# A change to a kernel

A Trainium2 kernel in raw Bass. Each change is traced through the code before it is run; then its result is given, and at the end why.

## The inputs

From the reference program:

~~~python
kernel_name = 'mk_flamingo_gated_d2_seqx_r4_9e6c19'
~~~

The reference program's inputs, by name, type and shape:

~~~text
x: float32 [4, 512, 256]
ctx_2048: float32 [4, 512, 512]
g_xattn: float32 [2]
g_ffn: float32 [2]
L0_xattn_w_qkv: float32 [768, 256]
L0_xattn_w_proj: float32 [256, 256]
L0_xattn_b_proj: float32 [256]
L0_ffn_Win: float32 [256, 64]
L0_ffn_bin_: float32 [64]
L0_ffn_W1: float32 [64, 16]
L0_ffn_b1: float32 [64, 16]
L0_ffn_W2: float32 [64, 16]
L0_ffn_b2: float32 [64]
L0_ffn_Wout: float32 [64, 256]
L0_ffn_bout: float32 [256]
L1_xattn_Wq: float32 [256, 1024]
L1_xattn_Wkv: float32 [512, 2048]
L1_xattn_null_kv: float32 [2, 64]
L1_xattn_Wout: float32 [1024, 256]
L1_xattn_ln_scale: float32 [256]
L1_xattn_ln_bias: float32 [256]
L1_ffn_Wg: float32 [256, 8]
L1_ffn_bg: float32 [8]
L1_ffn_W1: float32 [8, 256, 1024]
L1_ffn_W2: float32 [8, 1024, 256]
L1_ffn_W3: float32 [8, 256, 1024]
~~~

## The kernel

This version passes the check below. Parts that the changes do not touch are left out, as marked.

~~~python
from contextlib import ExitStack
import concourse.bass as bass
from concourse import mybir
F32 = mybir.dt.float32
F32R = mybir.dt.float32r
U32 = mybir.dt.uint32
ALU = mybir.AluOpType
ACT = mybir.ActivationFunctionType
AX_X = mybir.AxisListType.X
P = 128
BANK = 512
LN_EPS = 1e-5
# ... lines 13 to 15 left out
class Shapes:
    def __init__(self, x, ctx, w_win, w_router, moe_w1, null_kv, wq1):
        self.B, self.N, self.D = x.shape
        self.M, self.C = ctx.shape[1], ctx.shape[2]
        self.TT = self.N // P
        self.T = self.B * self.TT
# ... lines 22 to 33 left out
class Norm:
# ... lines 35 to 37 left out
    def statistics(self, dve, rows, eps):
        for _ in self.statistics_steps(dve, rows, eps):
            pass
    def statistics_steps(self, dve, rows, eps):
        nc, n = self.nc, self.tiles
        dve.drain()
        for t in range(n):
            nc.vector.bn_stats(self.stats[:, t, :], rows(t))
        yield
        dve.drain()
        for t in range(n):
            nc.vector.bn_aggr(self.mv[:, t, :], self.stats[:, t, :])
        dve.drain()
        var, guess, half, tmp = (self.work[:, i, 0:n] for i in range(4))
        nc.vector.tensor_scalar(var, self.mv[:, 0:n, 1], 1.0, eps, ALU.mult, ALU.add)
        dve.drain()
        nc.vector.tensor_scalar(tmp.bitcast(U32), var.bitcast(U32), 1, None, ALU.logical_shift_right)
        nc.vector.tensor_scalar(half, var, -0.5, None, ALU.mult)
        dve.drain()
        nc.vector.tensor_scalar(guess.bitcast(U32), tmp.bitcast(U32), -1.0, float(RSQRT_MAGIC), ALU.mult, ALU.add)
        yield
        dve.drain()
        for _ in range(self.STEPS):
            nc.vector.tensor_tensor(tmp, guess, guess, ALU.mult)
            dve.drain()
            nc.vector.tensor_tensor(tmp, tmp, half, ALU.mult)
            dve.drain()
            nc.vector.scalar_tensor_tensor(out=guess, in0=tmp, scalar=1.5, in1=guess, op0=ALU.add, op1=ALU.mult)
            dve.drain()
        self.rstd = guess
        yield
    def apply(self, out, row, t):
        return self.nc.vector.tensor_scalar(out, row, self.mv[:, t, 0:1], self.work[:, 1, t:t + 1],
                                            ALU.subtract, ALU.mult)
def norm_rows(dve, norm, x, out, b, tiles, with_statistics=True):
    if with_statistics:
        norm.statistics(dve, lambda t: x[:, b * tiles + t, :], LN_EPS)
    for t in range(tiles):
        last = norm.apply(out[:, b * tiles + t, :], x[:, b * tiles + t, :], t)
    return last
def layer0(nc, s, g, bank, wide, dram):
    T, H, DH, N, D, B = s.TT, s.H, s.DH0, s.N, s.D, s.B
    ST = 64
    M_ROW = 2 * DH
    LAST = slice(M_ROW + 1, M_ROW + 1 + DH)
    HQ = 4
    QUADS = H // HQ
    NQ = B * QUADS
    SLOTS = 3
    KT = s.KT0
    NCTX = KT - T
    SCALE = float(DH) ** -0.5
    PT_RING = 6
    MAXES = HQ * T * 2
# ... lines 92 to 123 stand in the diff
    slots.update({(TAIL, 1, c): ("oT", B - 1, c) for c in range(2)})
    slots.update({(TAIL, 2, h): ("out", B - 1, h) for h in range(2)})
    slots.update({(TAIL, 3, c): ("xT2", B - 1, c) for c in range(2)})
    slots[TAIL, 4, 0] = ("sin", B - 1)
    slots.update({(TAIL, 5, h): ("ffn", B - 1, h) for h in range(2)})
    def read_by_dve(fill):
        return fill[0] in ("tok", "out", "ffn")
# ... lines 131 to 137 stand in the diff
            fill_bank[slots[at]] = START_BANKS[n % len(START_BANKS)]
        elif at[0] == TAIL:
            fill_bank[slots[at]] = TAIL_BANKS[n % len(TAIL_BANKS)]
        else:
            fill_bank[slots[at]] = MISC
        fill_before[slots[at]] = user.get(fill_bank[slots[at]])
        user[fill_bank[slots[at]]] = slots[at]
    first_users = {}
    for at in sorted(slots):
        if at[0] < 0:
            first_users[fill_bank[slots[at]]] = slots[at]
    with ExitStack() as ctx:
        def sb(name, shape, dt=F32):
            return ctx.enter_context(nc.sbuf_tensor("l0_" + name, shape, dt))
        def sem(name):
            return ctx.enter_context(nc.semaphore("l0_" + name))
        w_qkv = sb("w_qkv", [P, s.DC, 3 * D])
        w_proj = sb("w_proj", [P, s.DC, D])
        b_proj = sb("b_proj", [P, D])
        w_in = sb("w_in", [P, s.DC, P])
        w_out = sb("w_out", [P, D])
        b_out = sb("b_out", [P, D])
        b_in = sb("b_in", [P, 1])
        w1 = sb("w1", [P, 8])
        b1 = sb("b1", [P, 8])
        w2 = sb("w2", [P, 8])
        b2 = sb("b2", [P, 1])
        gates_raw = sb("gates_raw", [P, 4])
        raw = sb("raw", [P, T + KT, D])
        v_raw = sb("v_raw", [P, KT, D])
        xn = sb("xn", [P, T, D])
        xT = sb("xT", [P, s.DC, N])
        ffn_xn = sb("ffn_xn", [P, T, D])
        ffn_xT = sb("ffn_xT", [P, s.DC, N])
        q_stack = sb("q_stack", [P, T, HQ, ST])
        k_stack = sb("k_stack", [P, KT, HQ, ST])
        kT = sb("kT", [P, SLOTS, 2, KT * P], F32R)
        qT = sb("qT", [P, SLOTS, HQ, N], F32R)
        v_ones = sb("v_ones", [P, SLOTS, KT, HQ, 2 * DH])
        max_cols = sb("max_cols", [P, T, P])
        tile_max = sb("tile_max", [P, 2, T, HQ, 2])
# ... lines 179 to 187 left out
        norm = Norm(nc, T, sb("stats", [P, T, 6]), sb("mv", [P, T, 2]), sb("work", [P, 4, T]))
        norm_ffn = Norm(nc, T, sb("ffn_stats", [P, T, 6]), sb("ffn_mv", [P, T, 2]), sb("ffn_work", [P, 4, T]))
        q_raw, k_raw = raw[:, 0:T, :], raw[:, T:T + KT, :]
        gates_loaded = sem("gates_loaded")
        gates_ready = sem("gates_ready")
        biases_loaded = sem("biases_loaded")
        biases_ready = sem("biases_ready")
        qkv_loaded = sem("qkv_loaded")
        loaded = sem("weights_loaded")
        x_loaded = [sem(f"x_loaded_{b}") for b in range(B)]
        ctx_k_loaded = sem("ctx_k_loaded")
        ctx_v_loaded = sem("ctx_v_loaded")
        filled = sem("constants_filled")
        xn_ready = sem("xn_ready")
        k_rounded = sem("k_rounded")
        k_dup = sem("k_dup")
        q_rounded = sem("q_rounded")
        q_dup = sem("q_dup")
        v_ready = sem("v_ready")
        misc_psum = sem("misc_psum")
        misc_act = sem("misc_read_act")
        misc_dve = sem("misc_read_dve")
        max_psum = sem("max_psum")
        max_read = sem("max_read")
        negmax = sem("negmax")
        rows_dve = sem("rows_dve")
        s_psum = sem("s_psum")
        exp_done = sem("exp_done")
        pv_done = sem("pv_done")
        pv_copied = sem("pv_copied")
        bias_added = sem("bias_added")
        xn2_ready = sem("xn2_ready")
        unit_ready = sem("unit_ready")
        unit_used = sem("unit_used")
        def tokens(b):
            return g["x"][:, b * T:(b + 1) * T, :]
        def heads_of(src, quad):
            return src[:, :, quad * HQ * DH:(quad + 1) * HQ * DH].rearrange("p t (h d) -> p t h d", h=HQ)
        def maxes(q, kt):
            first = MAXES * q + 4 * kt + MAX_AHEAD
            return [m for m in range(first, first + 4) if 0 <= m < MAXES * NQ]
# ... lines 229 to 234 stand in the diff
        with nc.Block() as block:
            @block.sync
            def _(sp):
                def load_tokens(b):
                    sp.dma_start(tokens(b), dram["x"][b].rearrange("(t p) n -> p t n", p=P)).then_inc(x_loaded[b], 16)
                def load_keys(b):
                    sp.dma_start(k_raw[:, 0:NCTX, :], dram["ctx"][b][:, 0:D].rearrange("(t p) n -> p t n", p=P)
                                 ).then_inc(ctx_k_loaded, 16)
                def load_values(b):
                    sp.dma_start(v_raw[:, 0:NCTX, :], dram["ctx"][b][:, D:2 * D].rearrange("(t p) n -> p t n", p=P)
                                 ).then_inc(ctx_v_loaded, 16)
                load_tokens(0)
                sp.dma_start(w_qkv[:], dram["w_qkvT"].rearrange("(c p) n -> p c n", p=P)).then_inc(qkv_loaded, 16)
                load_keys(0)
                load_values(0)
                sp.dma_start(b_proj[:], dram["b_proj"].partition_broadcast(P)).then_inc(biases_loaded, 16)
                sp.dma_start(b_out[:], dram["b_out"].partition_broadcast(P)).then_inc(biases_loaded, 16)
                for b in range(1, B):
                    load_tokens(b)
                sp.dma_start(w_proj[:], dram["w_projT"].rearrange("(c p) n -> p c n", p=P)).then_inc(loaded, 16)
                for half in range(2):
                    sp.dma_start(w_in[:, :, half * s.FM:(half + 1) * s.FM],
                                 dram["w_in"].rearrange("(c p) n -> p c n", p=P)).then_inc(loaded, 16)
                    rows = slice(half * s.FM, (half + 1) * s.FM)
                    sp.dma_start(w_out[rows, :], dram["w_out"]).then_inc(loaded, 16)
                    sp.dma_start(b_in[rows, :], dram["b_in"].unsqueeze(1)).then_inc(loaded, 16)
                    for dst, src in ((w1, "w1"), (b1, "b1"), (w2, "w2")):
                        sp.dma_start(dst[rows, :], dram[src][:, 8 * half:8 * half + 8]).then_inc(loaded, 16)
                sp.wait_ge(filled, 1)
                sp.dma_start(b2[0:s.FM, :], dram["b2"].unsqueeze(1)).then_inc(loaded, 16)
                for b in range(1, B):
                    sp.wait_ge(k_dup, b * QUADS)
                    load_keys(b)
                    sp.wait_ge(v_ready, b * QUADS)
                    load_values(b)
            @block.tensor
            def _(pe):
                def wait_read(fill):
                    pe.wait_ge(misc_dve if read_by_dve(fill) else misc_act, read_no[fill])
                    if fill[0] == "max":
                        pe.wait_ge(rows_dve, fill[1] + 1)
                def max_scores(m):
                    q, h, t, half = max_of(m)
                    if m % MAXES == 0:
# ... lines 279 to 296 stand in the diff
                    for i in range(2):
                        last = nc.tensor.matmul(bank(2 * (n % 2) + i), kT[:, q % SLOTS, c, kt * P:(kt + 1) * P],
                                                qT[:, q % SLOTS, 2 * c + i, :], start=True, stop=True)
                    last.then_inc(s_psum, 1)
                def weigh_values(q, kt):
                    n = 2 * (q * KT + kt)
                    pe.wait_ge(exp_done, n + 2)
                    if kt == 0:
                        pe.wait_ge(v_ready, q + 1)
                        if q >= 1:
                            pe.wait_ge(pv_copied, q)
                        else:
                            wait_read(first_users[O_BANK])
                    for j in range(HQ):
                        last = nc.tensor.matmul(bank(O_BANK)[32 * j:32 * j + 32, :], v_ones[:, q % SLOTS, kt, j, :],
                                                probs[:, (n + j // 2) % PT_RING, j % 2, :],
                                                start=(kt == 0), stop=(kt == KT - 1), tile_position=(0, 32 * j),
                                                skip_group_check=True)
                    last.then_inc(pv_done, 1)
                def transposes(out, sources):
                    for i, src in enumerate(sources):
                        last = nc.tensor.transpose(out[:, i * P:(i + 1) * P], src, g["ident"][:])
                    return last
                def fill(at):
                    if at not in slots:
                        return
                    what = slots[at]
                    kind, (x, y) = what[0], (what[1:] + (0,))[0:2]
                    out = bank(fill_bank[what])
                    if fill_before[what] is not None:
                        wait_read(fill_before[what])
                    if kind == "k":
                        if y == 0:
                            pe.wait_ge(filled, 1)
                            pe.wait_ge(k_dup, x + 1)
                        last = transposes(out, [k_stack[:, 2 * y + k, 2 * c:2 * c + 2, :].rearrange("p h r -> p (h r)")
                                                for c in range(2) for k in range(2)])
                    elif kind == "q":
                        if y == 0:
                            pe.wait_ge(q_dup, x + 1)
# ... lines 337 to 344 left out
                    elif kind == "xT":
# ... lines 346 to 348 left out
                    elif kind == "qk":
                        if y == 0:
                            pe.wait_ge(misc_act, read_no["xT", x, s.DC - 1])
                            if x == 0:
                                pe.wait_ge(qkv_loaded, 16)
                        for c in range(s.DC):
                            last = nc.tensor.matmul(out, xT[:, c, y * P:(y + 1) * P], w_qkv[:, c, 0:2 * D],
                                                    start=(c == 0), stop=(c == s.DC - 1))
                    elif kind == "v":
                        for t in range(2):
                            for c in range(s.DC):
                                last = nc.tensor.matmul(out[:, t * D:(t + 1) * D], xT[:, c, (2 * y + t) * P:(2 * y + t + 1) * P],
# ... lines 361 to 374 left out
                    elif kind == "xT2":
                        pe.wait_ge(xn2_ready, (x + 1) * T)
                        last = transposes(out, [ffn_xn[:, t, y * P:(y + 1) * P] for t in range(T)])
                    elif kind == "sin":
                        pe.wait_ge(misc_act, read_no["xT2", x, s.DC - 1])
# ... lines 380 to 404 left out
                weigh_values(NQ - 1, KT - 1)
                pe.wait_ge(exp_done, 2 * NQ * KT)
                pe.wait_ge(max_read, MAXES * NQ)
# ... lines 408 to 411 left out
            def _(act):
# ... lines 413 to 418 left out
                def keep_sums(q):
# ... lines 420 to 422 left out
                    nc.scalar.activation(pv[:], bank(O_BANK), ACT.Copy).then_inc(pv_copied, 1)
                def read_fill(at):
# ... lines 425 to 430 left out
                    if kind == "k":
                        if x >= SLOTS and y == 0:
                            act.wait_ge(s_psum, 2 * KT * (x - SLOTS + 1))
                        last = nc.scalar.activation(kT[:, x % SLOTS, :, 2 * y * P:2 * (y + 1) * P],
                                                    src.rearrange("p (c n) -> p c n", c=2), ACT.Copy)
                    elif kind == "q":
                        if x == 0 and y == 0:
                            act.wait_ge(filled, 1)
                        for i in range(2):
                            rows = slice(i * ST, (i + 1) * ST)
                            last = nc.scalar.activation(qT[rows, x % SLOTS, 2 * y + i, :], src[rows, :], ACT.Copy)
                    elif kind == "max":
                        for h in range(2):
                            row = row_of(h)
                            last = nc.scalar.activation(qT[row:row + 1, x % SLOTS, h, :], src[32 * h:32 * h + 1, :], ACT.Copy)
                    elif kind == "xT":
                        last = nc.scalar.activation(xT[:, y, :], src, ACT.Copy)
                    elif kind == "qk":
# ... lines 449 to 460 left out
                    elif kind == "xT2":
# ... lines 462 to 467 left out
                def unit(b, i):
                    k = 8 * b + i
                    if i == 0:
                        act.wait_ge(misc_act, read_no["sin", b])
# ... lines 472 to 475 left out
                for i in range(2):
                    for j, name in enumerate(("g_xattn", "g_ffn")):
# ... lines 478 to 481 left out
                for q, kt in steps:
# ... lines 483 to 490 left out
                    for i, at in enumerate(UNIT_AT):
                        if b >= 1 and at == (r, kt):
                            unit(b - 1, i)
                keep_sums(NQ - 1)
                for at in sorted(slots):
                    if at[0] == TAIL:
                        read_fill(at)
                        if slots[at][0] == "sin":
                            for i in range(8):
                                unit(B - 1, i)
            @block.gpsimd
            def _(pool):
                def add_bias(b, bias, n):
# ... lines 504 to 506 left out
                        pool.wait_ge(misc_dve, read_no["out", b, 1])
                    for t in range(T):
                        nc.gpsimd.tensor_tensor(x_bias[:, t, :], tokens(b)[:, t, :], bias[:], ALU.add).then_inc(bias_added, 1)
                nc.gpsimd.memset(g["ident"][:], 0.0)
                nc.gpsimd.memset(b2[:], 0.0)
                pool.drain()
                nc.gpsimd.affine_select(out=g["ident"][:], in_=g["ident"][:], compare_op=ALU.not_equal, fill=1.0,
                                        base=0, pattern=[[-1, P]], channel_multiplier=1)
                nc.gpsimd.memset(max_cols[:], 0.0)
                nc.gpsimd.memset(qT[:].bitcast(F32), 0.0).then_inc(filled, 1)
                nc.gpsimd.memset(v_ones[:], 1.0)
                pool.drain()
                for q in range(NQ + 1):
                    b, r = divmod(q - 2, QUADS)
                    if q < NQ:
                        quad = q % QUADS
                        pool.wait_ge(q_rounded, q + 1)
                        nc.gpsimd.tensor_copy(q_stack[:, :, :, DH:2 * DH], q_stack[:, :, :, 0:DH])
                        nc.gpsimd.tensor_tensor(q_stack[:, :, :, LAST], heads_of(q_raw, quad), q_stack[:, :, :, 0:DH],
                                                ALU.subtract).then_inc(q_dup, 1)
                        pool.wait_ge(k_rounded, q + 1)
                        nc.gpsimd.tensor_copy(k_stack[:, :, :, LAST], k_stack[:, :, :, 0:DH])
                        nc.gpsimd.tensor_tensor(k_stack[:, :, :, DH:2 * DH], heads_of(k_raw, quad), k_stack[:, :, :, 0:DH],
                                                ALU.subtract).then_inc(k_dup, 1)
                        if quad == 0:
                            pool.wait_ge(ctx_v_loaded, 16 * (q // QUADS + 1))
                            pool.wait_ge(misc_act, read_no["v", q // QUADS, 1])
                        if q >= SLOTS:
                            pool.wait_ge(pv_done, KT * (q - SLOTS + 1))
                        nc.gpsimd.tensor_copy(v_ones[:, q % SLOTS, :, :, 0:DH], heads_of(v_raw, quad)).then_inc(v_ready, 1)
                    if q == 0:
                        pool.wait_ge(biases_ready, 1)
                    if b >= 1 and r == 0:
                        add_bias(b - 1, b_proj, 0)
                    if b >= 1 and r == 1:
                        add_bias(b - 1, b_out, 1)
                add_bias(B - 1, b_proj, 0)
                add_bias(B - 1, b_out, 1)
            @block.vector
            def _(dve):
# ... lines 547 to 553 stand in the diff
                    dve.drain()
                    nc.vector.tensor_reduce(out=max_cols[:, :, 0:P:32].bitcast(F32R), in_=tile_max[:, q % 2],
                                            axis=AX_X, op=ALU.max, negate=True).then_inc(negmax, 1)
                def place_rows(q):
                    fill = ("max", q)
                    dve.wait_ge(misc_psum, fill_no[fill] + 1)
                    for h in range(2, HQ):
                        row = row_of(h)
                        last = nc.vector.tensor_copy(qT[row:row + 1, q % SLOTS, h, :],
                                                     bank(fill_bank[fill])[32 * h:32 * h + 1, :])
                    last.then_inc(rows_dve, 1)
                def round_keys(q):
                    b, quad = divmod(q, QUADS)
                    if quad == 0:
                        dve.wait_ge(ctx_k_loaded, 16 * (b + 1))
                        dve.wait_ge(misc_act, read_no["qk", b, T - 1])
                    if q >= 1:
                        dve.wait_ge(misc_psum, fill_no["k", q - 1, 3] + 1)
                    nc.vector.tensor_copy(k_stack[:, :, :, 0:DH].bitcast(F32R), heads_of(k_raw, quad)).then_inc(k_rounded, 1)
                def round_queries(q):
                    b, quad = divmod(q, QUADS)
                    if quad == 0:
                        dve.wait_ge(misc_act, read_no["qk", b, T - 1])
                    if q >= 1:
                        dve.wait_ge(misc_psum, fill_no["q", q - 1, 1] + 1)
                    nc.vector.tensor_copy(q_stack[:, :, :, 0:DH].bitcast(F32R), heads_of(q_raw, quad)).then_inc(q_rounded, 1)
                def normalize(q):
                    b, quad = divmod(q, QUADS)
                    fill = ("tok", q)
                    if b >= 1 and quad == 0:
                        dve.wait_ge(misc_psum, fill_no["oT", b - 1, s.DC - 1] + 1)
                    dve.wait_ge(misc_psum, fill_no[fill] + 1)
                    o = bank(fill_bank[fill]).rearrange("p (t j d) -> p t j d", t=T, j=HQ)
                    nc.vector.reciprocal(recip[:], o[:, :, :, DH])
                    dve.drain()
                    for t in range(T):
                        last = nc.vector.tensor_tensor(o_tok[:, t, HQ * quad:HQ * (quad + 1), :], o[:, t, :, 0:DH],
                                                       recip[:, t, :].unsqueeze(2).to_broadcast([P, HQ, DH]), ALU.mult)
                    last.then_inc(misc_dve, 1)
                def add_result(kind, b, h, gate, n):
                    fill = (kind, b, h)
                    dve.wait_ge(misc_psum, fill_no[fill] + 1)
                    dve.wait_ge(bias_added, (2 * b + n) * T + 2 * h + 2)
                    for t in range(2):
                        x_t = tokens(b)[:, 2 * h + t, :]
                        last = nc.vector.scalar_tensor_tensor(out=x_t, in0=bank(fill_bank[fill])[:, t * D:(t + 1) * D],
                                                              scalar=gate, in1=x_bias[:, 2 * h + t, :], op0=ALU.mult,
                                                              op1=ALU.add)
                    last.then_inc(misc_dve, 1)
                def add_attention(b, h):
                    add_result("out", b, h, g["gates"][:, 0:1], 0)
                def add_ffn(b, h):
                    add_result("ffn", b, h, g["gates"][:, 1:2], 1)
                def norm_tokens(b):
                    for t in range(T):
                        norm.apply(xn[:, t, :], tokens(b)[:, t, :], t).then_inc(xn_ready, 1)
                def norm_rows2(b):
                    for t in range(T):
                        norm_ffn.apply(ffn_xn[:, t, :], tokens(b)[:, t, :], t).then_inc(xn2_ready, 1)
                def weigh_unit(b, i):
                    k = 8 * b + i
                    dve.wait_ge(unit_ready, k + 1)
                    if i == 0:
                        if b >= 1:
                            dve.wait_ge(misc_psum, fill_no["ffn", b - 1, 1] + 1)
                        else:
                            dve.wait_ge(loaded, 16 * 14)
                        nc.vector.tensor_scalar(gated[:], units[:, 0, :], w2[:, 0:1], b2[:, 0:1], ALU.mult,
                                                ALU.add).then_inc(unit_used, 1)
                    else:
                        dve.drain()
                        nc.vector.scalar_tensor_tensor(out=gated[:], in0=units[:, i % 2, :], scalar=w2[:, i:i + 1],
                                                       in1=gated[:], op0=ALU.mult, op1=ALU.add).then_inc(unit_used, 1)
                chain = {}
                def piece(q, kt):
                    b, r = divmod(q, QUADS)
                    if kt == 2 and q >= 1:
# ... lines 631 to 648 stand in the diff
                            chain["ffn"] = norm_ffn.statistics_steps(dve, lambda t: tokens(b - 1)[:, t, :], LN_EPS)
                        if kt in (0, 1, 3):
                            next(chain["ffn"])
                        if kt == 4:
                            norm_rows2(b - 1)
                    for i, at in enumerate(UNIT_AT):
                        if b >= 1 and at == (r, kt):
# ... lines 656 to 663 stand in the diff
                for _ in norm.statistics_steps(dve, lambda t: tokens(0)[:, t, :], LN_EPS):
                    pass
                norm_tokens(0)
                nc.vector.memset(k_stack[:], 0.0)
                nc.vector.memset(q_stack[:], 0.0)
                dve.drain()
                nc.vector.memset(k_stack[:, :, :, M_ROW:M_ROW + 1], 1.0)
                dve.wait_ge(gates_ready, 1)
                dve.wait_ge(biases_loaded, 32)
                nc.vector.tensor_scalar(b_proj[:], b_proj[:], g["gates"][:, 0:1], None, ALU.mult)
                nc.vector.tensor_scalar(b_out[:], b_out[:], g["gates"][:, 1:2], None, ALU.mult).then_inc(biases_ready, 1)
                for q, kt in steps:
                    ahead = maxes(q, kt)
                    for m in ahead[0:3]:
                        take_max(m)
                    piece(q, kt)
                    for m in ahead[3:4]:
                        take_max(m)
                    late_piece(q, kt)
                normalize(NQ - 1)
                for h in range(2):
                    add_attention(B - 1, h)
                for _ in norm_ffn.statistics_steps(dve, lambda t: tokens(B - 1)[:, t, :], LN_EPS):
                    pass
                norm_rows2(B - 1)
                for i in range(8):
                    weigh_unit(B - 1, i)
                for h in range(2):
                    add_ffn(B - 1, h)
def layer1(nc, s, g, bank, wide, dram):
    T, H, DH, N, D = s.TT, s.H, s.DH1, s.N, s.D
    PAIRS = H // 2
    KT = s.KT1
    SCALE = float(DH) ** -0.5
    GROUPS = s.B * PAIRS
    LAST = PAIRS - 1
    MISC, O_BANK = 7, 6
    O_RING = PAIRS + 2
    ident, x_resid, gates, routed = g["ident"], g["x"], g["gates"], g["routed"][:, :, 0:s.D]
    slots = {}
    for i in range(-3, GROUPS):
# ... lines 705 to 719 left out
        if b + 1 < s.B and p == 5:
            late = {c: ("xT", b + 1, c) for c in range(s.DC)}
        if b + 1 < s.B and p == 6:
            late = {0: ("null", b + 1), 1: ("v", b + 1, 0, 0)}
        if b + 1 < s.B and p == 7:
            late = {y: ("v", b + 1, 0, 1 + y) for y in range(2)}
        if b + 1 == s.B and p == 7:
            late[0] = ("null_probs", b)
        slots.update({(i, 3, y): fill for y, fill in late.items()})
    def read_by_dve(fill):
        return fill[0] in ("k", "null") or fill[0] == "xT" and fill[2] == 1
    fills = [slots[at] for at in sorted(slots)]
    fill_no = {fill: n for n, fill in enumerate(fills)}
    read_no = {fill: sum(read_by_dve(f) == read_by_dve(fill) for f in fills[:n + 1]) for n, fill in enumerate(fills)}
    with ExitStack() as ctx:
        def sb(name, shape, dt=F32):
            return ctx.enter_context(nc.sbuf_tensor("l1_" + name, shape, dt))
        def sem(name):
            return ctx.enter_context(nc.semaphore(name))
# ... lines 739 to 750 left out
        xT = sb("xT", [P, s.DC, N])
# ... lines 752 to 769 left out
        norm = Norm(nc, T, stats, mv, work)
# ... lines 771 to 800 left out
        def tokens(b):
            return x_resid[:, b * T:(b + 1) * T, :]
# ... lines 803 to 807 left out
        with nc.Block() as block:
            @block.sync
            def _(sp):
# ... lines 811 to 817 left out
                for b in range(1, s.B):
# ... lines 819 to 821 left out
            def _(pe):
# ... lines 823 to 834 left out
                def project_queries(i):
# ... lines 836 to 838 left out
                    for c in range(s.DC):
                        last = nc.tensor.matmul(bank(MISC), wq[:, c, p * P:(p + 1) * P], xT[:, c, :],
                                                start=(c == 0), stop=(c == s.DC - 1))
                    return last
                def project_keys(i, chunks):
# ... lines 844 to 848 left out
                    for c in chunks:
                        last = nc.tensor.matmul(bank(MISC), wk[:, c, p * P:(p + 1) * P], ctxT[:, c, :],
                                                start=(c == 0), stop=(c == s.CC - 1))
                    return last
                def values(b, half, kt):
                    if b == 0 and half == 0 and kt == 0:
                        pe.wait_ge(wv_loaded, 16)
                    for c in range(s.CC):
                        last = nc.tensor.matmul(bank(MISC), ctxT[:, c, kt * P:(kt + 1) * P],
                                                wv[:, c, half * BANK:(half + 1) * BANK],
                                                start=(c == 0), stop=(c == s.CC - 1))
                    return last
                def transpose_tokens(b, c):
                    pe.wait_ge(xn_ready, (b + 1) * T)
                    for t in range(T):
                        last = nc.tensor.transpose(bank(MISC)[:, t * P:(t + 1) * P], rows[:, t, c * P:(c + 1) * P], ident[:])
                    return last
                def null_scores(b):
                    if b == 0:
                        pe.wait_ge(w_null_ready, 1)
                    for t in range(T):
                        for c in range(s.DC):
                            last = nc.tensor.matmul(bank(MISC)[:, t * H:(t + 1) * H], xT[:, c, t * P:(t + 1) * P],
                                                    w_null[:, c, :], start=(c == 0), stop=(c == s.DC - 1))
                    return last
                def null_values():
                    pe.wait_ge(wo_loaded, 16)
                    pe.wait_ge(null_v_ready, 1)
                    for p in range(PAIRS):
                        last = nc.tensor.matmul(bank(MISC)[:, 0:D], null_v_cols[:, p * P:(p + 1) * P], wo[:, p, :],
                                                start=(p == 0), stop=(p == PAIRS - 1))
                    return last
                def transpose_null(b):
                    pe.wait_ge(null_cols_ready, b + 1)
                    for t in range(T):
                        last = nc.tensor.transpose(bank(MISC)[:, t * P:(t + 1) * P], null_cols[:, t, :], ident[:])
# ... lines 885 to 889 left out
                def fill(at):
# ... lines 891 to 905 left out
                    elif kind == "xT":
# ... lines 907 to 913 left out
                    else:
                        if rest[1] == 0:
                            pe.wait_ge(o_read, (rest[0] + 1) * PAIRS)
                        last = project_output(bank(MISC)[:, 0:D], *rest)
# ... lines 918 to 929 left out
                def weigh_values(i, kt):
# ... lines 931 to 937 left out
                    for j in range(2):
                        h = 2 * p + j
                        last = nc.tensor.matmul(bank(O_BANK)[j * DH:(j + 1) * DH, :], v_sb[:, kt, h * DH:(h + 1) * DH],
# ... lines 941 to 960 left out
                pe.wait_ge(misc_act, read_no["null_probs", s.B - 1])
                for t in range(T):
                    project_output(bank(t)[:, 0:D], s.B - 1, t).then_inc(out_psum, 1)
            @block.scalar
            def _(act):
# ... lines 966 to 982 left out
                def read_fill(at):
# ... lines 984 to 988 left out
                    if kind == "q":
# ... lines 990 to 992 left out
                        last = nc.scalar.activation(q_sb[:, i % 2, :], bank(MISC), ACT.Copy)
                    elif kind == "v":
                        b, half, kt = rest
                        if b >= 1:
                            act.wait_ge(pv_done, KT * PAIRS * b - (KT * PAIRS // 2 if half == 0 else 0))
                        last = nc.scalar.activation(v_sb[:, kt, half * BANK:(half + 1) * BANK], bank(MISC), ACT.Copy)
                    elif kind == "xT":
                        last = nc.scalar.activation(xT[:, rest[1], :], bank(MISC), ACT.Copy)
                    elif kind == "w_null_v":
                        last = nc.scalar.activation(w_null_v[:], bank(MISC)[:, 0:D], ACT.Copy)
                    elif kind == "null_probs":
                        last = nc.scalar.activation(null_pT[:], bank(MISC), ACT.Copy)
                    else:
                        last = nc.scalar.activation(rows[:, rest[1], :], bank(MISC)[:, 0:D], ACT.Copy)
# ... lines 1007 to 1014 left out
                def keep_result(i):
# ... lines 1016 to 1019 left out
                    nc.scalar.activation(oT[:, i % O_RING, :], bank(O_BANK), ACT.Copy).then_inc(o_read, 1)
# ... lines 1021 to 1032 left out
            def _(pool):
                nc.gpsimd.memset(null_cols[:], 0.0).then_inc(filled, 1)
                def add_bias(b):
                    x_b = tokens(b)
# ... lines 1037 to 1045 left out
                for b in range(s.B):
# ... lines 1047 to 1049 left out
                scale_output(s.B - 1)
            @block.vector
            def _(dve):
                def maxima(i, t):
                    n = i * T + t
                    dve.wait_ge(s_psum, n + 1)
                    nc.vector.reduce_max(row_max[:, t, :], wide(2 * (t % 2)).rearrange("p (j m) -> p j m", j=2), AX_X)
# ... lines 1057 to 1070 left out
                def read_fill(at):
# ... lines 1072 to 1076 left out
                    if kind == "k":
# ... lines 1078 to 1080 left out
                        last = nc.vector.tensor_copy(k_sb[:, i % 2, :], bank(MISC))
                    elif kind == "xT":
                        last = nc.vector.tensor_copy(xT[:, rest[1], :], bank(MISC))
                    else:
                        b = rest[0]
                        last = nc.vector.tensor_scalar(s_null[:, b % 2], bank(MISC)[:, 0:T * H].rearrange(
                            "p (t h) -> p t h", t=T), -SCALE, None, ALU.mult)
                    last.then_inc(misc_dve, 1)
                def token_statistics(b):
                    return norm.statistics_steps(dve, lambda t: tokens(b)[:, t, :], LN_EPS)
                def output_statistics(source):
                    return norm_out.statistics_steps(dve, source, LN_OUT_EPS)
                def norm_tokens(b, some):
                    for t in some:
                        norm.apply(rows[:, t, :], tokens(b)[:, t, :], t).then_inc(xn_ready, 1)
                def route_tokens(b, some):
                    for t in some:
                        norm.apply(routed[:, b * T + t, :], tokens(b)[:, t, :], t)
# ... lines 1099 to 1101 left out
                def add_output(b, some):
                    for t in some:
                        dve.wait_ge(bias_added, b * T + t + 1)
                        dve.wait_ge(scaled, b * T + t + 1)
                        nc.vector.tensor_tensor(tokens(b)[:, t, :], tokens(b)[:, t, :], rows[:, t, :], ALU.add)
# ... lines 1107 to 1117 left out
                def prepare_w_null():
                    dve.wait_ge(wq_loaded, 16)
                    dve.wait_ge(small_loaded, 16 * 5)
                    for c in range(s.DC):
# ... lines 1122 to 1124 left out
                        last = nc.vector.reduce_sum(w_null[:, c, :], w_null_tmp, AX_X)
                        dve.drain()
                    last.then_inc(w_null_ready, 1)
                def prepare_null_v():
                    dve.wait_ge(misc_psum, last_fill("xT", 0, 1))
# ... lines 1130 to 1137 left out
                def extra(b, p, r):
# ... lines 1139 to 1147 left out
                    if b + 1 < s.B:
                        if at == (1, 0):
                            steps["tokens"] = token_statistics(b + 1)
                        if p == 1 and r < 3:
                            next(steps["tokens"])
# ... lines 1153 to 1193 left out
                add_output(s.B - 1, range(T))
def experts(nc, s, g, bank, dram, out):
    T, D, E, N, B = s.T, s.D, s.E, s.N, s.B
    TB = s.TT
# ... lines 1198 to 1213 left out
    with ExitStack() as ctx:
        def sb(name, shape, dt=F32):
            return ctx.enter_context(nc.sbuf_tensor("moe_" + name, shape, dt))
        def sem(name):
            return ctx.enter_context(nc.semaphore(name))
# ... lines 1219 to 1225 left out
        before = sb("before", [P, E, E])
# ... lines 1227 to 1252 left out
        norm = Norm(nc, TB, stats, mv, work)
# ... lines 1254 to 1268 left out
        with ExitStack() as inner:
            xT = inner.enter_context(nc.sbuf_tensor("moe_xT", [P, s.DC, T * P], F32))
            cmp = inner.enter_context(nc.sbuf_tensor("moe_cmp", [P, T, E, E], F32))
            tie = inner.enter_context(nc.sbuf_tensor("moe_tie", [P, T, E, E], F32))
            with nc.Block() as block:
# ... lines 1274 to 1302 left out
                def _(dve):
                    for b in range(NB):
                        if b == NB - 1:
                            norm_rows(dve, norm, g["x"], xn[:, :, 0:D], b, TB).then_inc(xn_ready, 1)
                        dve.wait_ge(xT_psum, 2 * b + 2)
                        nc.vector.tensor_copy(xT[:, 1, b * N:(b + 1) * N], bank(2 * (b % 2) + 1)).then_inc(xT_dve, 1)
# ... lines 1309 to 1313 left out
                def _(act):
                    for b in range(NB):
                        act.wait_ge(xT_psum, 2 * b + 1)
                        nc.scalar.activation(xT[:, 0, b * N:(b + 1) * N], bank(2 * (b % 2)), ACT.Copy).then_inc(xT_act, 1)
                @block.tensor
                def _(pe):
                    def logits_of(blocks):
# ... lines 1321 to 1323 left out
                        for t in range(blocks[0] * TB, (blocks[-1] + 1) * TB):
                            for c in range(s.DC):
                                last = nc.tensor.matmul(bank(4)[:, t * E:(t + 1) * E], xT[:, c, t * P:(t + 1) * P],
# ... lines 1327 to 1341 left out
            with nc.Block() as block:
                @block.vector
                def _(dve):
# ... lines 1345 to 1357 left out
                    nc.vector.reduce_sum(rank[:], cmp[:], AX_X)
# ... lines 1359 to 1364 left out
                    nc.vector.reduce_max(top[:, 0, :], logits[:], AX_X)
                    dve.drain()
                    nc.vector.reduce_sum(top[:, 1, :], work8[:], AX_X)
# ... lines 1368 to 1393 left out
                    nc.vector.reduce_sum(n_tiles[:, 0, 1:E + 1], full[:], AX_X)
# ... lines 1395 to 1406 left out
                    nc.vector.reduce_sum(tile_expert[:], past[:], AX_X)
# ... lines 1408 to 1414 left out
                    for k in range(TOP):
                        nc.vector.reduce_sum(slot[:, k, :], chosen[:, k], AX_X)
# ... lines 1417 to 1470 left out
        with nc.Block() as block:
# ... lines 1472 to 1501 left out
            def _(pe):
# ... lines 1503 to 1511 left out
                def up(k):
# ... lines 1513 to 1516 left out
                    for n in range(2):
                        for c in range(s.DC):
                            hi, lo = w13_hi[:, k % SPLITS, n * s.DC + c, :], w13_lo[:, k % SPLITS, n * s.DC + c, :]
                            for j, (w, x_part) in enumerate(((hi, xs_hi), (hi, xs_lo), (lo, xs_hi))):
# ... lines 1521 to 1523 left out
                def down(k):
# ... lines 1525 to 1530 left out
                    for h in range(HALVES):
                        rows_h = slice(h * P, (h + 1) * P)
                        for j, (h_part, w) in enumerate(((hid_hi, hi), (hid_hi, lo), (hid_lo, hi))):
# ... lines 1534 to 1685 left out
def flamingo(nc, dram, out):
    s = Shapes(dram["x"], dram["ctx"], dram["w_in"], dram["w_router"], dram["moe_w1"], dram["null_kv"], dram["wq"])
    with ExitStack() as ctx:
        def sb(name, shape, dt=F32):
            return ctx.enter_context(nc.sbuf_tensor(name, shape, dt))
        psum = ctx.enter_context(nc.psum_tensor("psum", [P, 8 * BANK], F32))
        def bank(i):
            return psum[:, i * BANK:(i + 1) * BANK]
# ... lines 1694 to 1724 left out
~~~

## The check

Each version is built for the chip and then run in the instruction-level simulator with its race detector on. The run must end, and the outputs must be finite and agree with the reference within bounds. A version can fail by a data race, a semaphore race, a deadlock, NaN or inf, wrong values, a read of memory that it has not written, or a refusal by the build. The simulator fills memory that was never written with NaN and refuses most reads of bytes that still belong to an earlier tile.

## Change 1, to the kernel above

~~~diff
--- before.py
+++ after.py
@@ -92,32 +92,34 @@
     MAX_AHEAD = MAXES + 12
     MISC, O_BANK = 7, 6
     TAIL = NQ + 1
-    UNIT_AT = ((2, 1), (2, 3), (2, 4), (2, 4), (2, 5), (2, 6), (2, 7), (3, 0))
+    UNIT_AT = ((2, 3), (2, 4), (2, 4), (2, 5), (2, 6), (2, 7), (3, 0), (3, 0))
     slots = {}
     for q in range(-QUADS, NQ):
         b, r = divmod(q, QUADS)
         if 0 <= q + 2 < NQ:
-            slots[q, 0, 0] = ("q", q + 2, 0)
-            for k, at in enumerate(((1, 0), (2, 1), (3, 0), (4, 0))):
-                slots[(q,) + at] = ("k", q + 2, k)
+            slots.update({(q, kt, 0): ("k", q + 2, k) for k, kt in enumerate((0, 1, 3, 4))})
             slots[q, 5, 0] = ("q", q + 2, 1)
         if 0 <= q + 1 < NQ:
             slots[q, 6, 0] = ("max", q + 1)
+        if 0 <= q + 3 < NQ:
+            slots[q, 7, 0] = ("q", q + 3, 0)
         if q >= 1:
             slots[q, 1, 1] = ("tok", q - 1)
         if b + 1 < B and r == 0:
-            slots.update({(q, 7, c): ("xT", b + 1, c) for c in range(2)})
+            slots[q, 7 if b == 0 else 2, 1] = ("xT", b + 1, 0)
         if b + 1 < B and r == 1:
-            slots.update({(q, kt, 1): ("qk", b + 1, t) for t, kt in enumerate((0, 3, 4, 5))})
+            slots[q, 0, 1] = ("xT", b + 1, 1)
+            slots.update({(q, 2 + t, 1): ("qk", b + 1, t) for t in range(T)})
         if b + 1 < B and r == 2:
-            slots.update({(q, 3 + h, 1): ("v", b + 1, h) for h in range(2)})
+            slots.update({(q, (6 if b < 0 else 3) + h, 1): ("v", b + 1, h) for h in range(2)})
         if b >= 1 and r == 0:
             slots.update({(q, 3 + c, 1): ("oT", b - 1, c) for c in range(2)})
-            slots.update({(q, 5 + h, 1): ("out", b - 1, h) for h in range(2)})
+            slots.update({(q, 5 + 2 * h, 1): ("out", b - 1, h) for h in range(2)})
         if b >= 1 and r == 1:
-            slots.update({(q, 7, c): ("xT2", b - 1, c) for c in range(2)})
+            slots[q, 7, 1] = ("xT2", b - 1, 0)
         if b >= 1 and r == 2:
-            slots[q, 0, 1] = ("sin", b - 1)
+            slots[q, 0, 1] = ("xT2", b - 1, 1)
+            slots[q, 2, 1] = ("sin", b - 1)
         if b >= 1 and r == 3:
             slots.update({(q, 3 + h, 1): ("ffn", b - 1, h) for h in range(2)})
     slots[TAIL, 0, 0] = ("tok", NQ - 1)
@@ -131,7 +133,7 @@
     fills = [slots[at] for at in sorted(slots)]
     fill_no = {fill: n for n, fill in enumerate(fills)}
     read_no = {fill: sum(read_by_dve(f) == read_by_dve(fill) for f in fills[:n + 1]) for n, fill in enumerate(fills)}
-    START_BANKS, TAIL_BANKS = (MISC, O_BANK, 0, 1, 2, 3), (0, 1, 2, 3, 4, 5)
+    START_BANKS, TAIL_BANKS, FIRST_BANKS = (MISC, O_BANK), (0, 1, 2, 3, 4, 5), (4, 5, 0, 1, 2, 3)
     fill_bank, fill_before, user = {}, {}, {}
     for n, at in enumerate(sorted(slots)):
         if at[0] < 0:
@@ -229,6 +231,8 @@
         def max_of(m):
             h, part = divmod(m % MAXES, 2 * T)
             return m // MAXES, h, part // 2, part % 2
+        def max_bank(m):
+            return FIRST_BANKS[m % len(FIRST_BANKS)] if m < MAXES else 4 + m % 2
         def row_of(h):
             return (h % 2) * ST + M_ROW
         steps = [(q, kt) for q in range(-QUADS, NQ) for kt in range(KT)]
@@ -279,18 +283,16 @@
                         pe.wait_ge(misc_act, read_no["k", q, 3])
                     if m % MAXES == MAXES // 2:
                         pe.wait_ge(misc_act, read_no["q", q, 1])
-                    if m >= 2:
-                        pe.wait_ge(max_read, m - 1)
-                    nc.tensor.matmul(bank(4 + m % 2), qT[:, q % SLOTS, h, t * P:(t + 1) * P],
+                    ring = len(FIRST_BANKS) if m < MAXES else 2
+                    if m >= ring:
+                        pe.wait_ge(max_read, m - ring + 1)
+                    nc.tensor.matmul(bank(max_bank(m)), qT[:, q % SLOTS, h, t * P:(t + 1) * P],
                                      kT[:, q % SLOTS, h // 2, half * BANK:(half + 1) * BANK],
                                      start=True, stop=True).then_inc(max_psum, 1)
                 def scores(q, kt, c):
                     n = 2 * (q * KT + kt) + c
                     if n >= 2:
                         pe.wait_ge(exp_done, n - 1)
-                    else:
-                        for i in range(2):
-                            wait_read(first_users[2 * c + i])
                     if kt == 0 and c == 0:
                         pe.wait_ge(misc_act, read_no["max", q])
                         pe.wait_ge(rows_dve, q + 1)
@@ -547,7 +549,7 @@
                 def take_max(m):
                     q, h, t, half = max_of(m)
                     dve.wait_ge(max_psum, m + 1)
-                    nc.vector.reduce_max(tile_max[:, q % 2, t, h, half:half + 1], bank(4 + m % 2), AX_X).then_inc(max_read, 1)
+                    nc.vector.reduce_max(tile_max[:, q % 2, t, h, half:half + 1], bank(max_bank(m)), AX_X).then_inc(max_read, 1)
                 def negate_max(q):
                     if q >= 1:
                         dve.wait_ge(misc_psum, fill_no["max", q - 1] + 1)
@@ -631,18 +633,19 @@
                         normalize(q - 1)
                     if kt == 5 and 0 <= q + 1 < NQ:
                         negate_max(q + 1)
+                    if kt == 6 and 0 <= q + 3 < NQ:
+                        round_queries(q + 3)
                     if kt == 6 and 0 <= q + 1 < NQ:
                         place_rows(q + 1)
-                    if kt == 6 and 0 <= q + 3 < NQ:
-                        round_queries(q + 3)
                     if kt == 7 and 0 <= q + 3 < NQ:
                         round_keys(q + 3)
-                    if r == 3 and b + 2 < B and kt in (1, 3, 4):
+                    if (r == 3 and 0 <= b < B - 2 or q == 0) and kt in (1, 3, 4):
+                        n = b + 2 if r == 3 else 1
                         if kt == 1:
-                            dve.wait_ge(x_loaded[b + 2], 16)
-                            chain["tokens"] = norm.statistics_steps(dve, lambda t: tokens(b + 2)[:, t, :], LN_EPS)
+                            dve.wait_ge(x_loaded[n], 16)
+                            chain["tokens"] = norm.statistics_steps(dve, lambda t: tokens(n)[:, t, :], LN_EPS)
                         next(chain["tokens"])
-                    if r == 0 and 0 <= b < B - 1 and kt == 3:
+                    if r == 0 and 0 <= b < B - 1 and kt == (6 if b == 0 else 0):
                         norm_tokens(b + 1)
                     if r == 1 and b >= 1:
                         if kt == 0:
@@ -656,8 +659,8 @@
                             weigh_unit(b - 1, i)
                 def late_piece(q, kt):
                     b, r = divmod(q, QUADS)
-                    if b >= 1 and r == 0 and kt in (5, 6):
-                        add_attention(b - 1, kt - 5)
+                    if b >= 1 and r == 0 and kt in (5, 7):
+                        add_attention(b - 1, (kt - 5) // 2)
                     if b >= 1 and r == 3 and kt in (3, 4):
                         add_ffn(b - 1, kt - 3)
                 dve.wait_ge(x_loaded[0], 16)
~~~

### Trace

1. The diff, hunk by hunk.
 - Slot table: `UNIT_AT` moves later; "k" goes to (q,{0,1,3,4},0); "q" part 0 moves to (q-3,7,0); xT, qk, v, out, xT2 and sin are re-timed.
 - Banks: `START_BANKS` shrinks to (7,6); new `FIRST_BANKS` (4,5,0,1,2,3).
 - `max_bank(m)`: a six-bank ring for m < MAXES.
 - PE: the max ring wait changes; `scores` loses its `first_users` waits.
 - DVE: `take_max` reads `max_bank(m)`.
 - DVE: `round_queries` goes before `place_rows`; the token statistics, `norm_tokens` and `add_attention` move.

2. Constants. HQ=4, T=4 (qk uses T, N=512), MAXES=32, QUADS=H/4; r reaches 3, so QUADS=4. KT=8, MAX_AHEAD=44, NQ=4B. `maxes(q,kt)` gives first = 32q+4kt+44. For q=-2, kt=5: -64+20+44=0. So quad 0's maxes run from (-2,5) to (-1,4), and quad 1's start at (-1,5).

3. Slots for "q". `0 <= q+3 < NQ` gives ("q",0,0) at (-3,7,0), and ("q",0,1) at (-2,5,0). "k" of 0 falls at (-2,0),(−2,1),(−2,3),(−2,4). The q-part-0 fill waits q_dup ≥ x+1, hence `round_queries(x)`, which sits in piece (x-3,6). For x=0 that is (-3,6), before slot (-3,7). Good. `round_queries(q)` with q>=1 waits misc_psum for ("q",q-1,1) at (q-3,5), one step earlier; satisfied.

4. Does the qk data precede it? For b=-1, r=1, q=-3: xT(0,0) at q=-4: `7 if b == 0 else 2` gives (-4,2,1); xT(0,1) at (-3,0,1); qk at (-3,2..5,1). `round_queries(0)` at (-3,6) waits read_no["qk",0,3] on misc_act. `round_keys(0)` at (-3,7) follows. ("k",0,0) at (-2,0) waits k_dup 1. Order holds. v at (-2,6),(-2,7): v_ready for q=0 comes from Pool after misc_act read_no["v",0,1].

5. Does Pool hold something up? Pool does q_dup, k_dup, v for q=0, then q=1. For q=0 it waits for v(0,1), filled at (-2,7,1). Then q=1 waits q_rounded 2, and q_dup 2 is needed by ("q",1,0) at (-2,7,0). Sorted order puts (-2,7,0) before (-2,7,1). So PE at slot (-2,7,0) waits q_dup ≥ 2. Pool reaches q=1's `q_dup` increment only after q=0's `v_ready`, which waits `misc_act` ≥ read_no["v",0,1]. That read follows the PE fill ("v",0,1) in slot (-2,7,1), which PE issues after (-2,7,0). Is this a cycle?

6. Test the exact index. `(6 if b < 0 else 3) + h`: b=-1 at q=-2 (divmod(-2,4) = (-1,2)), so v 0 at (-2,6,1), v 1 at (-2,7,1). ("q",1,0): q+3=1 gives q=-2, slot (-2,7,0). Pool's code: `if quad == 0: pool.wait_ge(misc_act, read_no["v", q // QUADS, 1])` sits in iteration q=0, before iteration 1's `q_dup`. PE's "q" branch: `if y == 0: pe.wait_ge(q_dup, x + 1)`, here q_dup ≥ 2. read_no of v counts all ACT fills up to v(0,1), which includes ("q",1,0) too. So misc_act cannot reach it without PE passing slot (-2,7,0).

7. Could PE issue fills out of slot order within a step? The driver loop is in lines 380 to 404, left out; `fill(at)` is called by step and third index. `fill_no`, `fill_before` and `read_no` follow sorted order, and misc_psum counts compared with `fill_no[fill] + 1` require PE to issue in that order. A step might call fill((q,kt,1)) before fill((q,kt,0)) only by breaking these counts. In the old table ("q",q+2,0) at (q,0,0) needed q_dup; ("q",1,0) was at (-1,0,0), after v at (-2,3..4,1), so no cycle existed.

8. The same test in the steady state. b=0, r=2, q=2: v(1,h) at (2,3,1),(2,4,1). ("q",4,0) at (1,7,0), needing q_dup 5, with Pool iterations 0..3 complete; iteration 3 waits pv_done ≥ 8·1 for SLOTS=3, met during quad 0. Iteration 4's v wait follows q_dup 5 and k_dup 5; ("q",5,0) at (2,7,0) needs q_dup 6, after v(1,1) at (2,4,1). No cycle there: h=1 lands at 4 < 7. Only the b<0 case places v at step 7.

9. Is there an alternative increment of q_dup? The only `q_dup` increment printed is Pool's `tensor_tensor(...).then_inc(q_dup, 1)`, one per iteration, and Pool is one stream. The first increment gives 1; value 2 needs iteration 1. `q_rounded` is no help, since DVE has done round_queries(1) at (-2,6).

10. Remaining places, briefly.
 - First banks: quad 0's maxes use banks 0–5 with a ring of six, waiting max_read ≥ m-5. For m=32 (bank 4) the ring is 2, waiting max_read ≥ 31; bank 4's last quad-0 user is m=30 and bank 5's is m=31, both ordered.
 - Removed waits in `scores`: banks 0–3 no longer hold start fills. The first scores at (0,0) overwrite banks 0–3, read by maxes 26–29; max 32 and later are issued from (-1,5) and require max_read ≥ 31 before PE proceeds. That closes it.
 - `first_users[O_BANK]` still exists, since START_BANKS contains 6.
 - Statistics: q==0 uses n=1, and `norm_tokens(1)` at (0,6) follows the third `next` at kt 4. `norm_tokens(b+1)` writes xn at (0,6), and xT(1,0) is at (0,7,1).
 - `add_attention` at kt 5 and 7 matches the out slots at 5 and 7.

11. Weighing. Steps 5 to 7 give a closed loop at startup: PE at ("q",1,0) waits for q_dup 2; Pool waits for misc_act of v(0,1); ACT's read of v(0,1) waits for PE's fill, one slot later. No schedule breaks it if the fills are issued in sorted order, which the counting demands. The hidden Shapes and driver lines are the only doubt. The other edits checked in step 10 are ordered. The forecast is that the run stops with engines waiting on each other.

Verdict before the run: it deadlocks (chance of passing: 7 in 100).

### Result

The version deadlocked.

~~~text
DeadlockException: Deadlock detected!
simulate(): machine quiescent with 62 timeline(s) still parked — deadlock:
  core 0 I-171: parked on SemWait { wait: SyncWait { sync_type: semaphore, id: 117, ant_name: Some("l0_q_dup"), wait_mode: sem_ge_imm, wait_value: Some(2), wait_reg: None }, receive_overhead_ns: 29 }
  core 0 I-3715: parked on SemWait { wait: SyncWait { sync_type: semaphore, id: 119, ant_name: Some("l0_misc_psum"), wait_mode: sem_ge_imm, wait_value: Some(14), wait_reg: None }, receive_overhead_ns: 8 }
~~~

## Trying a fix

Steps 5 to 7 found it. The wait on `l0_q_dup` for 2 is PE's at slot (-2,7,0), for ("q",1,0). That fill has number 13, so `l0_misc_psum` for 14 fits its reader. A repair can place ("v",0,1) before it; starting "v" at 5 does so and keeps the early "q" slots.

~~~diff
--- before.py
+++ after.py
@@ -112,5 +112,5 @@
             slots.update({(q, 2 + t, 1): ("qk", b + 1, t) for t in range(T)})
         if b + 1 < B and r == 2:
-            slots.update({(q, (6 if b < 0 else 3) + h, 1): ("v", b + 1, h) for h in range(2)})
+            slots.update({(q, (5 if b < 0 else 3) + h, 1): ("v", b + 1, h) for h in range(2)})
         if b >= 1 and r == 0:
             slots.update({(q, 3 + c, 1): ("oT", b - 1, c) for c in range(2)})
~~~

The "v" fills of the first batch now stand at (-2,5,1) and (-2,6,1), free slots after the last "qk" at (-3,5,1). Pool can finish iteration 0 and raise `q_dup` to 2 before PE needs it, as DVE rounds those queries at (-2,6). Fill counts follow the table. The remaining risk is ("q",3,0) at (0,7,0), which reuses quad 0's `qT` slot; its safety rests on the left-out order of ACT's exponentials and `read_fill`. A pass is likely. Chance of passing: 87 in 100.

The patched version passed the check.

The run confirms that no wait loop stops the simulated program and that no race was found; the patched version was not run on a chip. The patch cures the fault: it moves both value fills of the first batch one step earlier and leaves the rest of change 1 in place. The pass does not prove each hunk alone. The doubt about ("q",3,0), raised before this run, rested on left-out lines of ACT and cannot be settled from the printed code; only the run answers it, in that it reports no race. No other printed slot needs mending.

## Why change 1 failed

The rule comes from the code: each engine issues in order, so a fill may wait for a semaphore only if nothing that its raiser waits for first depends on that fill or a later one. In the kernel before the change ("q",1,0) stood at (-1,0,0), after both value fills at (-2,3,1) and (-2,4,1). A chip would hang too (not run); the Trainium skill's "Debugging Trainium Hangs" lists an unsatisfiable set of semaphore waits as a cause.

The trace in hindsight. The forecast was right, by the real cause. Steps 5 and 6 decided it, and both hold.

Step 7 inferred that PE issues fills in sorted order, with the driver loop left out; the stop at `l0_q_dup` fits it. Step 8's "met during quad 0" for `pv_done` 8 also rests on the left-out driver lines. It is doubtful: `weigh_values(NQ - 1, KT - 1)` stands after them, which suggests that each call comes a step late and that the eighth increment falls in quad 1. Even so it would come before slot (1,7,0), so step 8's conclusion would stand. Step 9's claim that DVE had done `round_queries(1)` is not shown by the message. The trace named no second fault, and the patched version passes with the other edits of change 1 in place.

To carry over. When a fill is moved earlier in a sorted issue table, list the semaphore it waits for, then every earlier wait of the engine that raises it, and check that no such wait needs the moved fill itself or one issued later; do this separately for start-up slots that have their own timing.
